# A change to a kernel

A Trainium2 kernel in raw Bass. Each change is traced through the code before it is run; then its result is given, and at the end why.

## The inputs

From the reference program:

~~~python
kernel_name = 'mk_decoder_preln_d1_seqx_r8_756cb6'
~~~

The reference program's inputs, by name, type and shape:

~~~text
x: float32 [4, 256, 256]
ctx_1024: float32 [4, 256, 128]
L0_attn_Wq: float32 [256, 2048]
L0_attn_Wk: float32 [256, 2048]
L0_attn_Wv: float32 [256, 2048]
L0_attn_Wb: float32 [256, 16]
L0_attn_bb: float32 [16]
L0_attn_Wg: float32 [256, 2048]
L0_attn_Wo: float32 [2048, 256]
L0_attn_qconv_w: float32 [2048, 4]
L0_attn_qconv_b: float32 [2048]
L0_attn_kconv_w: float32 [2048, 4]
L0_attn_kconv_b: float32 [2048]
L0_attn_qn_w: float32 [128]
L0_attn_qn_b: float32 [128]
L0_attn_kn_w: float32 [128]
L0_attn_kn_b: float32 [128]
L0_xattn_Wq: float32 [128, 128]
L0_xattn_bq: float32 [128]
L0_xattn_Wk: float32 [128, 128]
L0_xattn_bk: float32 [128]
L0_ffn_gate_weight: float32 [16, 256]
L0_ffn_e_score_correction_bias: float32 [16]
L0_ffn_gate_w: float32 [16, 128, 256]
L0_ffn_up_w: float32 [16, 128, 256]
L0_ffn_down_w: float32 [16, 256, 128]
L0_ffn_sh_gate_w: float32 [256, 256]
L0_ffn_sh_up_w: float32 [256, 256]
L0_ffn_sh_down_w: float32 [256, 256]
~~~

## The kernel

This version passes the check below. Parts that the changes do not touch are left out, as marked.

~~~python
import math
from contextlib import ExitStack
import concourse.bass as bass
from concourse import mybir
F32 = mybir.dt.float32
F32R = mybir.dt.float32r
I32 = mybir.dt.int32
ALU = mybir.AluOpType
ACT = mybir.ActivationFunctionType
AX = mybir.AxisListType
P = 128
B, L, D = 4, 256, 256
T = B * L
TT = T // P
KT = D // P
N = 512
NCH = T // N
BPC = N // L
H = 16
G = 4
NG = H // G
NP = H // 2
PW = 2 * P
RT = TT * 16
TAPS = 4
PRM = TAPS + 3
DW = L + P
E_ROUTED, E_SHARED = 16, 2
E_ALL = E_ROUTED + E_SHARED
EG = 4
EPG = E_ROUTED // EG
TOPK_GROUP, TOP_K = 2, 4
ROUTED_SCALE = 2.5
EPS = 1e-5
RSQRT_SEED = 1597463007.0
VERY_NEGATIVE = -3.0e38
C_HEAD = 10
def c_values(g, k):
    n = G * g + k if isinstance(g, int) else None
    if n is not None and n < 2:
        return 2 + 8 * n
    return g * (C_HEAD * G) + (C_HEAD * k - 2)
def c_project(g, k):
    last = isinstance(g, int) and G * g + k == H - 1
    return c_values(g, k) + (0 if last else 2)
def c_scores(g, k):
    first = isinstance(g, int) and G * g + k < 2
    return c_project(g, k) + (0 if first else 2)
def c_outputs(g, k):
    return c_scores(g, k) + B
def head(g, k):
    return (g + k // G if k // G else g), k % G
def has(g, k):
    return not isinstance(g, int) or 0 <= G * g + k < H
def units(g, k, per, more=0):
    return g * (G * per) + (k * per + more)
def uses(g, k, ring):
    return g * (G // ring) + (k // ring + 1)
class Steps:
    def __init__(self, eng, sem, body=0):
        self.eng, self.sem, self.n, self.g, self.body = eng, sem, 0, 0, body
    def did(self, ins):
        ins.then_inc(self.sem, 1)
        self.n += 1
        return self.n
    def after(self, n):
        if self.n and n:
            self.eng.wait_ge(self.sem, self.g * self.body + n)
    def enter(self, g):
        self.g, self.start = g, self.n
    def leave(self, rounds):
        assert self.n - self.start == self.body, (self.n - self.start, self.body)
        self.g, self.n = 0, self.n + self.body * (rounds - 1)
def decoder_layer(nc, x_in, ctx_in, xw_in, xb_in, wb_in, bb_in, w_in, prm_in, wv_in, wo_in,
                  rw_in, rb_in, ident_in, tie_in, out):
    obet_rows = nc.dram_tensor("obet_rows", [H, B * DW], F32).ap()
    route_rows = nc.dram_tensor("route_rows", [E_ROUTED, T], F32).ap()
    ctx = ExitStack()
    with ctx:
        def sb(name, cols, dt=F32, parts=P):
            return ctx.enter_context(nc.sbuf_tensor(name, [parts, cols], dt))
        def sem(name):
            return ctx.enter_context(nc.semaphore(name))
# ... lines 84 to 86 left out
        xT_hi = sb("xT_hi", KT * T, F32R)
        xT_lo = sb("xT_lo", KT * T, F32R)
        attT = sb("attT", KT * T)
        dmask = sb("dmask", B * DW)
# ... lines 91 to 120 left out
        xb = sb("xbias", 2)
        xT = qk
        ctxT = raw[:, 0:T]
        xw = raw[:, T:T + 2 * P]
# ... lines 125 to 127 left out
        wb = gate[:, 0:KT * H]
        bb = gate[0:H, 64:65]
        betaT = gate[0:H, 3 * T:4 * T]
        obetT = gate[0:H, T:T + B * DW]
# ... lines 132 to 140 left out
        more, same, before, tile_start = (raw[:, i * RT:(i + 1) * RT] for i in range(4))
# ... lines 142 to 149 left out
        wb_hi, wb_lo = act_hi[:, 0:KT * H], act_lo[:, 0:KT * H]
        def two(n, c):
            return slice(n % 2 * T + c * N, n % 2 * T + (c + 1) * N)
        def e_bank(n, c, j):
            return bank[6 + j] if isinstance(n, int) and n == 2 and c == 0 else e_ring[2 * c + j]
        def e_count(n, c):
            if isinstance(n, int) and n <= E_SHARED:
                return n + E_SHARED * c
            return n * NCH + (c + 1 - NCH)
        def weighted(n, c):
            if n <= E_SHARED:
                return prod[:, two(n, c)]
            o = n % 2 * 3 * T + c * N
            return gate[:, o:o + N]
        def early(n):
            return (wv_hi[:, 64:64 + 3 * D], wv_lo[:, 64:64 + 3 * D]) if n == 3 else (
                wo_hi[:, 0:3 * D], wo_lo[:, 0:3 * D])
        bank = [ctx.enter_context(nc.psum_tensor(f"bank{i}", [P, N], F32)) for i in range(8)]
        a_ring, t_ring, c_ring = bank[0:2], bank[2:6], bank[6:8]
        e_ring, y_acc = bank[0:4], bank[4:8]
        p_acc = bank[2:6]
        mix_acc = bank[4:8]
        energy = (bank[0], bank[1], bank[6], bank[7])
        att_units = (0, NCH, 1, NCH + 1)
        ld = {n: sem("ld_" + n) for n in
              ("const", "tie", "ctx", "beta", "router", "obet", "wo", "obet_rows", "route_rows", "out")}
        ld_x = [sem(f"ld_x{i}") for i in range(NCH)]
        ld_w = [sem(f"ld_w{i}") for i in range(2)]
        ld_down = [sem(f"ld_down{i}") for i in range(2)]
        ld_prm = [sem(f"ld_prm{i}") for i in range(G)]
        ld_wv = [sem(f"ld_wv{i}") for i in range(2)]
        ld_route = [sem(f"ld_route{i}") for i in range(2)]
        a_full, a_copied, gate_drained = sem("a_full"), sem("a_copied"), sem("gate_drained")
        t_full, t_drained = sem("t_full"), sem("t_drained")
        c_full, c_drained = sem("c_full"), sem("c_drained")
        w_hi_ready, w_lo_ready = sem("w_hi_ready"), sem("w_lo_ready")
        wv_hi_ready, wv_lo_ready = sem("wv_hi_ready"), sem("wv_lo_ready")
        down_hi_ready, down_lo_ready = sem("down_hi_ready"), sem("down_lo_ready")
        wo_hi_ready, wo_lo_ready = sem("wo_hi_ready"), sem("wo_lo_ready")
# ... lines 189 to 193 left out
        dve_step = sem("dve_step")
        ln_rstd, ln_norm_act, ln_norm_dve = sem("ln_rstd"), sem("ln_norm_act"), sem("ln_norm_dve")
        small_split = sem("small_split")
        ln_full, ln_out, ln_split = sem("ln_full"), sem("ln_out"), sem("ln_split")
        x_qk_full, x_qk_ready = sem("x_qk_full"), sem("x_qk_ready")
        x_energy, x_max, x_exp, x_recip = sem("x_energy"), sem("x_max"), sem("x_exp"), sem("x_recip")
        x_soft, x_attT_full, x_attT_ready = sem("x_soft"), sem("x_attT_full"), sem("x_attT_ready")
        x_mix_full, x_mixed = sem("x_mix_full"), sem("x_mixed")
        b_full, b_ready, b_tok_full, b_tok_ready = (
            sem("b_full"), sem("b_ready"), sem("b_tok_full"), sem("b_tok_ready"))
        b_lo_ready, r_lo_ready = sem("b_lo_ready"), sem("r_lo_ready")
        obet_ready, dmask_ready = sem("obet_ready"), sem("dmask_ready")
        r_full, r_score = sem("r_full"), sem("r_score")
        r_tok_full, r_tok_ready = sem("r_tok_full"), sem("r_tok_ready")
        r_ready, r_tr_full, r_tr_ready = sem("r_ready"), sem("r_tr_full"), sem("r_tr_ready")
        e_full, g_silu, u_prod = sem("e_full"), sem("g_silu"), sem("u_prod")
        e_weighted, e_hi, e_lo = sem("e_weighted"), sem("e_hi"), sem("e_lo")
        e_down = sem("e_down")
        y_full, y_added = sem("y_full"), sem("y_added")
        block = ctx.enter_context(nc.Block())
        @block.sync
        def _(sp):
            for c in range(NCH):
                sp.dma_start(x[:, c * T:(c + 1) * T], x_in[:, c * T:(c + 1) * T]).then_inc(ld_x[c], 16)
            sp.dma_start(xw, xw_in).then_inc(ld["ctx"], 16)
            sp.dma_start(ctxT, ctx_in).then_inc(ld["ctx"], 16)
            sp.dma_start(xb[:, :], xb_in).then_inc(ld["ctx"], 16)
            sp.dma_start(ident[:, :], ident_in).then_inc(ld["const"], 16)
            sp.dma_start(wb, wb_in).then_inc(ld["beta"], 16)
            sp.dma_start(bb, bb_in).then_inc(ld["beta"], 16)
            def load_weights(g, k):
                s = k % 2
                if not (isinstance(g, int) and G * g + k < 2):
                    sp.wait_ge(w_hi_ready, units(g, k, 1, -1))
                    sp.wait_ge(w_lo_ready, units(g, k, 1, -1))
                n = G * g + k
                sp.dma_start(w_raw[:, s * 3 * D:(s + 1) * 3 * D],
                             w_in[bass.ds(n, 1), :, :].rearrange("a p c -> (a p) c")).then_inc(ld_w[s], 16)
            def load_params(g, k):
                s = k % G
                if not (isinstance(g, int) and G * g + k < G):
                    sp.wait_ge(t_drained, units(g, k - G + 1, 8))
                n = G * g + k
                sp.dma_start(prm[:, s * 2 * PRM:(s + 1) * 2 * PRM],
                             prm_in[bass.ds(n, 1), :, :].rearrange("a p c -> (a p) c")).then_inc(ld_prm[s], 16)
            def load_obet(g, k):
                if not (isinstance(g, int) and G * g + k < 1):
                    sp.wait_ge(decay_ready, units(g, k, 1))
                n = G * g + k
                sp.dma_start(obet[:, :], obet_rows[bass.ds(n, 1), :].broadcast_to([P, B * DW])
                             ).then_inc(ld["obet"], 16)
            def load_values(pair, s):
                sp.dma_start(wv_raw[:, s * N:(s + 1) * N],
                             wv_in[bass.ds(pair, 1), :, :].rearrange("a p c -> (a p) c")).then_inc(ld_wv[s], 16)
            def load_projection(pair):
                if not (isinstance(pair, int) and pair == 0):
                    sp.wait_ge(wo_lo_ready, pair)
                sp.dma_start(wo_raw[:, :], wo_in[bass.ds(pair, 1), :, :].rearrange("a p c -> (a p) c")
                             ).then_inc(ld["wo"], 16)
            load_weights(0, 0)
            load_params(0, 0)
# ... lines 255 to 257 left out
            load_weights(0, 2)
            sp.dma_start(tie[:, :], tie_in).then_inc(ld["tie"], 16)
            sp.wait_ge(obet_ready, 2)
            sp.dma_start(obet_rows, obetT).then_inc(ld["obet_rows"], 16)
            sp.wait_ge(ld["obet_rows"], 16)
            load_obet(0, 0)
            def step(g, k):
# ... lines 265 to 285 left out
            def load_expert(n, s):
                m = n + (H - 1)
                sp.dma_start(w_raw[:, s * 3 * D:(s + 1) * 3 * D],
                             w_in[bass.ds(m, 1), :, :].rearrange("a p c -> (a p) c")).then_inc(ld_w[s], 16)
            sp.wait_ge(decay_ready, H)
            sp.dma_start(rw, rw_in).then_inc(ld["router"], 16)
            sp.dma_start(rb, rb_in.broadcast_to([P, E_ROUTED])).then_inc(ld["router"], 16)
            sp.wait_ge(w_lo_ready, H + 2)
            load_expert(4, 1)
# ... lines 295 to 297 left out
            sp.wait_ge(r_tr_ready, NCH)
            sp.dma_start(route_rows, routeT).then_inc(ld["route_rows"], 16)
            sp.wait_ge(ld["route_rows"], 16)
            def load_route(e, s):
                if not (isinstance(e, int) and e < 2):
                    sp.wait_ge(e_weighted, e * NCH - NCH)
                sp.dma_start(wbc[:, s * T:(s + 1) * T],
                             route_rows[bass.ds(e, 1), :].broadcast_to([P, T])).then_inc(ld_route[s], 16)
            def load_gate_up(n, s):
                sp.wait_ge(w_lo_ready, n + (H - 2))
                m = n + (H - 1)
                sp.dma_start(w_raw[:, s * 3 * D:s * 3 * D + 2 * D],
                             w_in[bass.ds(m, 1), :, 0:2 * D].rearrange("a p c -> (a p) c")).then_inc(ld_w[s], 16)
            def load_down(n, s):
                sp.wait_ge(down_lo_ready, n - 6)
                m = n + (H - 1)
                sp.dma_start(w_raw[:, s * 3 * D + 2 * D:(s + 1) * 3 * D],
                             w_in[bass.ds(m, 1), :, 2 * D:3 * D].rearrange("a p c -> (a p) c")
                             ).then_inc(ld_down[s], 16)
# ... lines 317 to 324 left out
            for u in range(TT // 2):
                sp.wait_ge(y_added, u + 1)
                sp.dma_start(out[:, u * N:(u + 1) * N], x[:, u * N:(u + 1) * N]).then_inc(ld["out"], 16)
            sp.wait_ge(ld["out"], 16 * (TT // 2))
        @block.gpsimd
        def _(pool):
            def split_low(g, k):
                s = k % 2
                pool.wait_ge(w_hi_ready, units(g, k, 1, 1))
                if not (isinstance(g, int) and G * g + k < 2):
                    pool.wait_ge(a_full, units(g, k - 1, 6))
                w = slice(s * 3 * D, (s + 1) * 3 * D)
                nc.gpsimd.tensor_tensor(w_lo[:, w], w_raw[:, w], w_hi[:, w].bitcast(F32),
                                        ALU.subtract).then_inc(w_lo_ready, 1)
            def low_values(pair, s):
                w = slice(s * N, (s + 1) * N)
                pool.wait_ge(wv_hi_ready, pair + 1)
                nc.gpsimd.tensor_tensor(wv_lo[:, w], wv_raw[:, w], wv_hi[:, w].bitcast(F32),
                                        ALU.subtract).then_inc(wv_lo_ready, 1)
            def last_tap(g, k, some):
                for u in some:
                    pool.wait_ge(taps_done, units(g, k, 4, u + 1))
                    y = conv_of[k % 2][:, u * N:(u + 1) * N].rearrange("p (b t) -> p b t", b=BPC)[:, :, TAPS - 1:L]
                    r = tap0[:, u * N:(u + 1) * N].rearrange("p (b t) -> p b t", b=BPC)[:, :, 0:L - TAPS + 1]
                    nc.gpsimd.tensor_tensor(y, r, y, ALU.add).then_inc(conv_done, 1)
            def gated_low(g, k, c):
                cc = slice(k % G * T + c * N, k % G * T + (c + 1) * N)
                pool.wait_ge(gated_hi_ready, units(g, k, NCH, c + 1))
                nc.gpsimd.tensor_tensor(gated_lo[:, cc], gated[:, c * N:(c + 1) * N], gated_hi[:, cc].bitcast(F32),
                                        ALU.subtract).then_inc(gated_lo_ready, 1)
            def low_projection(pair, s):
                w = slice(s * 2 * D, (s + 1) * 2 * D)
                pool.wait_ge(wo_hi_ready, pair + 1)
                nc.gpsimd.tensor_tensor(wo_lo[:, w], wo_raw[:, :], wo_hi[:, w].bitcast(F32),
                                        ALU.subtract).then_inc(wo_lo_ready, 1)
            pool.wait_ge(ln_rstd, NCH)
            split_low(0, 0)
            low_values(0, 0)
            split_low(0, 1)
            last_tap(0, 0, range(2 * NCH))
            def low_shared(g, k):
                if k % 2:
                    if has(g, k):
                        low_projection(g * 2 + k // 2, k // 2 % 2)
                elif has(g, k + 2):
                    low_values(g * 2 + (k // 2 + 1), (k // 2 + 1) % 2)
            last_tap(0, 1, (0,))
            split_low(0, 2)
            def step(g, k):
                pool.wait_ge(rstd_ready, units(g, k, 1, 1))
                if has(g, k - 1):
                    gated_low(*head(g, k - 1), 0)
# ... lines 377 to 397 left out
            def gate_up_low(n, s):
                w = slice(s * 3 * D, s * 3 * D + 2 * D)
                pool.wait_ge(w_hi_ready, n + H)
                nc.gpsimd.tensor_tensor(w_lo[:, w], w_raw[:, w], w_hi[:, w].bitcast(F32),
                                        ALU.subtract).then_inc(w_lo_ready, 1)
            def down_low(n, s):
                w = slice(s * 3 * D + 2 * D, (s + 1) * 3 * D)
                pool.wait_ge(down_hi_ready, n - 4)
                nc.gpsimd.tensor_tensor(w_lo[:, w], w_raw[:, w], w_hi[:, w].bitcast(F32),
                                        ALU.subtract).then_inc(down_lo_ready, 1)
            def early_low(n):
                hi, lo = early(n)
                s = 1 - n % 2
                pool.wait_ge(w_hi_ready, n + H)
                nc.gpsimd.tensor_tensor(lo, w_raw[:, s * 3 * D:(s + 1) * 3 * D], hi.bitcast(F32),
                                        ALU.subtract).then_inc(w_lo_ready, 1)
            def weigh(n, m, s, c):
                pool.wait_ge(u_prod, n * NCH + (c + 1 - NCH))
                if not (isinstance(n, int) and n < 5):
                    pool.wait_ge(e_hi, n * NCH + (c + 1 - 3 * NCH))
                    pool.wait_ge(e_lo, n * NCH + (c + 1 - 3 * NCH))
                nc.gpsimd.tensor_tensor(weighted(m, c), prod[:, two(m, c)],
                                        wbc[:, s * T + c * N:s * T + (c + 1) * N],
                                        ALU.mult).then_inc(e_weighted, 1)
            pool.wait_ge(x_mixed, 1)
            early_low(3)
            early_low(4)
            pool.wait_ge(r_ready, 1)
            gate_up_low(5, 0)
            gate_up_low(6, 1)
            def step(n, m, s, up=True, down=True):
                pool.wait_ge(ld_route[s], n * 8 - (1 + s) * 8)
                weigh(n, m, s, 0)
                if up:
                    gate_up_low(n + 1, 1 - s)
                weigh(n, m, s, 1)
                if down:
                    down_low(n, s)
# ... lines 436 to 445 left out
        def _(act):
            def half_norm(i, c):
                act.wait_ge(ln_rstd, NCH * i + c + 1)
                for t in (G * c, G * c + 1):
                    nc.scalar.activation(x_norm[:, t * D:(t + 1) * D], x[:, t * D:(t + 1) * D],
                                         ACT.Identity, scale=rstd[:, t:t + 1],
                                         bias=nmr[:, t:t + 1]).then_inc(ln_norm_act, 1)
            def half_out(i, c, dst):
                for kt in range(KT):
                    act.wait_ge(ln_full, (NCH * i + c) * KT + kt + 1)
                    nc.scalar.activation(dst[:, kt * T + c * N:kt * T + (c + 1) * N],
                                         bank[2 * c + kt][:, :], ACT.Copy).then_inc(ln_out, 1)
            def context_out(u):
                act.wait_ge(x_qk_full, u + 1)
                nc.scalar.activation(attT[:, u * N:(u + 1) * N], bank[4 + u][:, :], ACT.Identity,
                                     bias=xb[:, u // NCH:u // NCH + 1]).then_inc(x_qk_ready, 1)
            act.wait_ge(ld["beta"], 32)
            nc.scalar.activation(wb_hi, wb, ACT.Copy).then_inc(small_split, 1)
            def high(g, k):
                s = k % 2
                w = slice(s * 3 * D, (s + 1) * 3 * D)
                act.wait_ge(ld_w[s], uses(g, k, 2) * 16)
                if not (isinstance(g, int) and G * g + k < 2):
                    act.wait_ge(a_full, units(g, k - 1, 6))
                nc.scalar.activation(w_hi[:, w], w_raw[:, w], ACT.Copy).then_inc(w_hi_ready, 1)
            def high_values(g, k):
                s = (k // 2 + 1) % 2
                w = slice(s * N, (s + 1) * N)
                act.wait_ge(ld_wv[s], g * 16 + (16 if k == 0 else 32))
                if not (isinstance(g, int) and G * g + k < 2):
                    act.wait_ge(c_full, c_values(g, k - 2) + 2)
                nc.scalar.activation(wv_hi[:, w], wv_raw[:, w], ACT.Copy).then_inc(wv_hi_ready, 1)
            def first_taps(g, k, some):
                act.wait_ge(ld_prm[k % G], uses(g, k, G) * 16)
                for u in some:
                    act.wait_ge(a_full, units(g, k, 6, u + 1))
                    if not (isinstance(g, int) and G * g + k < 1):
                        act.wait_ge(conv_done, units(g, k - 1, 4, u + 1))
                    if not (isinstance(g, int) and G * g + k < 2):
                        act.wait_ge(t_full, units(g, k - 2, 8, u + 1))
                    o = (k % G) * 2 * PRM + (u // NCH) * PRM
                    nc.scalar.activation(conv_of[k % 2][:, u * N:(u + 1) * N], a_ring[u % 2][:, :], ACT.Identity,
                                         scale=prm[:, o + 3:o + 4], bias=prm[:, o + 4:o + 5])
                    nc.scalar.activation(tap0[:, u * N:(u + 1) * N], a_ring[u % 2][:, :], ACT.Copy,
                                         scale=prm[:, o:o + 1]).then_inc(a_copied, 1)
            def gates(g, k, some):
                if isinstance(g, int) and G * g + k == 1:
                    act.wait_ge(ld["obet_rows"], 16)
                for c in some:
                    act.wait_ge(a_full, units(g, k, 6, 4 + c + 1))
                    if not (isinstance(g, int) and G * g + k < G - 1):
                        act.wait_ge(c_full, c_scores(g, k - G + 1) + B)
                    nc.scalar.activation(gate[:, (k % G) * T + c * N:(k % G) * T + (c + 1) * N],
                                         a_ring[c % 2][:, :], ACT.Silu).then_inc(gate_drained, 1)
            def silu(g, k, some):
                for u in some:
                    act.wait_ge(conv_done, units(g, k, 4, u + 1))
                    c = conv_of[k % 2][:, u * N:(u + 1) * N]
                    nc.scalar.activation(c, c, ACT.Silu).then_inc(silu_done, 1)
# ... lines 505 to 515 left out
            def affine(g, k, some):
                for u in some:
                    o = (k % G) * 2 * PRM + (u // NCH) * PRM + TAPS + 1
                    act.wait_ge(t_full, units(g, k, 8, 4 + u + 1))
                    if not (isinstance(g, int) and G * g + k < 1):
                        act.wait_ge(c_full, c_scores(g, k - 1) + B)
                    nc.scalar.activation(qk[:, u * N:(u + 1) * N], t_ring[u][:, :], ACT.Identity,
                                         scale=prm[:, o:o + 1], bias=prm[:, o + 1:o + 2]).then_inc(t_drained, 1)
            def gated_high(g, k, c):
                cc = slice(k % G * T + c * N, k % G * T + (c + 1) * N)
                act.wait_ge(c_drained, c_outputs(g, k) + (c + 1))
                nc.scalar.activation(gated_hi[:, cc], gated[:, c * N:(c + 1) * N],
                                     ACT.Copy).then_inc(gated_hi_ready, 1)
            def high_projection(pair, s):
                w = slice(s * 2 * D, (s + 1) * 2 * D)
                act.wait_ge(ld["wo"], pair * 16 + 16)
                nc.scalar.activation(wo_hi[:, w], wo_raw[:, :], ACT.Copy).then_inc(wo_hi_ready, 1)
            high(0, 0)
            act.wait_ge(ld_wv[0], 16)
            nc.scalar.activation(wv_hi[:, 0:N], wv_raw[:, 0:N], ACT.Copy).then_inc(wv_hi_ready, 1)
            context_out(0)
            context_out(1)
            for c in range(NCH):
                half_norm(0, c)
            context_out(2)
            for c in range(NCH):
                half_out(0, c, xT_hi)
            context_out(3)
            high(0, 1)
            first_taps(0, 0, (0, 1))
            for c in range(NCH):
                act.wait_ge(b_full, c + 1)
                nc.scalar.activation(betaT[:, c * N:(c + 1) * N], bank[2 + c][0:H, :], ACT.Sigmoid,
                                     bias=bb).then_inc(b_ready, 1)
            first_taps(0, 0, (2, 3))
            gates(0, 0, range(NCH))
            first_taps(0, 1, (0, 1))
            silu(0, 0, range(2 * NCH))
            def shared_high(g, k):
                if k % 2:
                    high_projection(g * 2 + k // 2, k // 2)
                elif has(g, k + 2):
                    high_values(g, k)
            def context_exp(some):
                for t in some:
                    act.wait_ge(x_max, 2 * (t // 2) + 2)
                    nc.scalar.activation(att[:, t * L:(t + 1) * L],
                                         energy[t // 2][:, (t % 2) * L:(t % 2 + 1) * L], ACT.Exp,
                                         bias=small[:, t:t + 1],
                                         accum_out=small[:, TT + t:TT + t + 1]).then_inc(x_exp, 1)
            def context_soft(half):
                act.wait_ge(x_recip, half + 1)
                for t in range(half * G, (half + 1) * G):
                    nc.scalar.activation(att[:, t * L:(t + 1) * L], att[:, t * L:(t + 1) * L], ACT.Copy,
                                         scale=small[:, 2 * TT + t:2 * TT + t + 1]).then_inc(x_soft, 1)
            def context_att(half):
                for i, u in enumerate(att_units[2 * half:2 * half + 2], 2 * half):
                    act.wait_ge(x_attT_full, i + 1)
                    nc.scalar.activation(attT[:, u * N:(u + 1) * N], bank[i % 2][:, :],
                                         ACT.Copy).then_inc(x_attT_ready, 1)
            high(0, 2)
            silu(0, 1, (0,))
# ... lines 578 to 625 left out
            def early_high(n):
                hi, _ = early(n)
                s = 1 - n % 2
                act.wait_ge(ld_w[s], n * 8 + (8 * (H - 1 - s) + 16))
                if n == 3:
                    act.wait_ge(c_full, c_values(NG - 1, 2) + 2)
                else:
                    act.wait_ge(p_full, TT // 2)
                nc.scalar.activation(hi, w_raw[:, s * 3 * D:(s + 1) * 3 * D], ACT.Copy).then_inc(w_hi_ready, 1)
            def gate_up_high(n, s):
                act.wait_ge(ld_w[s], n * 8 + (8 * (H - 1 - s) + 16))
                if isinstance(n, int) and n < 7:
                    act.wait_ge(e_full, (n - 4) * 4)
                else:
                    act.wait_ge(e_full, n * 4 - 8)
                w = slice(s * 3 * D, s * 3 * D + 2 * D)
                nc.scalar.activation(w_hi[:, w], w_raw[:, w], ACT.Copy).then_inc(w_hi_ready, 1)
            def down_high(n, s):
                if not (isinstance(n, int) and n < 7):
                    act.wait_ge(ld_down[s], n * 8 - (40 + 8 * s))
                act.wait_ge(e_down, n - 2)
                w = slice(s * 3 * D + 2 * D, (s + 1) * 3 * D)
                nc.scalar.activation(w_hi[:, w], w_raw[:, w], ACT.Copy).then_inc(down_hi_ready, 1)
            def gate_silu(n, m, chunks=range(NCH)):
                for c in chunks:
                    act.wait_ge(e_full, e_count(n, c) * 2 - 1)
                    if not (isinstance(n, int) and n < 3):
                        act.wait_ge(u_prod, e_count(n - 2, c))
                    nc.scalar.activation(silu_g[:, two(m, c)], e_bank(n, c, 0)[:, :], ACT.Silu).then_inc(g_silu, 1)
            def act_high(n, m, chunks=range(NCH)):
                for c in chunks:
                    if m <= E_SHARED:
                        act.wait_ge(u_prod, e_count(n, c))
                    else:
                        act.wait_ge(e_weighted, n * NCH + (c + 1 - 3 * NCH))
                        act.wait_ge(e_down, n - 2)
                    nc.scalar.activation(act_hi[:, two(m, c)], weighted(m, c), ACT.Copy).then_inc(e_hi, 1)
# ... lines 663 to 683 left out
            def router_scores(c):
                act.wait_ge(r_full, c + 1)
                nc.scalar.activation(scoreT[:, c * N:(c + 1) * N], bank[4 + c][0:E_ROUTED, :],
                                     ACT.Sigmoid).then_inc(r_score, 1)
            router_scores(0)
            router_scores(1)
            act.wait_ge(r_tok_full, 1)
            nc.scalar.activation(score, bank[4][:, 0:TT * E_ROUTED], ACT.Copy).then_inc(r_tok_ready, 1)
            gate_silu(1, 1, (1,))
            act_high(1, 1, (1,))
# ... lines 694 to 698 left out
            for c in range(NCH):
                act.wait_ge(r_tr_full, c + 1)
                nc.scalar.activation(routeT[:, c * N:(c + 1) * N], e_ring[2 + c][0:E_ROUTED, :],
                                     ACT.Copy).then_inc(r_tr_ready, 1)
            def step(n, m, s, up=True):
                gate_silu(n, m)
                if up:
                    gate_up_high(n + 1, 1 - s)
                act_high(n, m)
                down_high(n, s)
# ... lines 709 to 721 left out
        def _(dve):
            steps = Steps(dve, dve_step, body=G * 15)
            def norm_factors(tiles, width, first=0):
                st = stats[:, 6 * first:6 * (first + tiles)].rearrange("p (t s) -> p s t", s=6)
                me, m2e, mo, m2o = st[:, 1, :], st[:, 2, :], st[:, 4, :], st[:, 5, :]
                c = slice(first, first + tiles)
                dif = steps.did(nc.vector.tensor_tensor(s_dif[:, c], me, mo, ALU.subtract))
                nc.vector.tensor_tensor(s_var[:, c], m2e, m2o, ALU.add)
                steps.after(dif)
                a = steps.did(nc.vector.scalar_tensor_tensor(
                    out=s_t[:, c], in0=s_dif[:, c], scalar=width / 4.0, in1=s_dif[:, c],
                    op0=ALU.mult, op1=ALU.mult))
                nc.vector.tensor_tensor(s_sum[:, c], me, mo, ALU.add)
                steps.after(a)
                a = steps.did(nc.vector.scalar_tensor_tensor(
                    out=s_var[:, c], in0=s_var[:, c], scalar=width * EPS, in1=s_t[:, c],
                    op0=ALU.add, op1=ALU.add))
                steps.after(a)
                a = steps.did(nc.vector.tensor_scalar(
                    s_y[:, c].bitcast(I32), s_var[:, c].bitcast(I32), -0.5,
                    RSQRT_SEED + 0.5 * math.log2(width) * 2 ** 23, ALU.mult, ALU.add))
                def square_times(factor):
                    steps.after(a)
                    b = steps.did(nc.vector.tensor_tensor(s_t[:, c], s_y[:, c], s_y[:, c], ALU.mult))
                    steps.after(b)
                    b = steps.did(nc.vector.scalar_tensor_tensor(
                        out=s_t[:, c], in0=s_t[:, c], scalar=factor / width, in1=s_var[:, c],
                        op0=ALU.mult, op1=ALU.mult))
                    steps.after(b)
                third = math.sqrt(3.0 / 8.0)
                square_times(third)
                a = steps.did(nc.vector.scalar_tensor_tensor(
                    out=s_t[:, c], in0=s_t[:, c], scalar=-10.0 / 3.0 * third, in1=s_t[:, c],
                    op0=ALU.add, op1=ALU.mult))
                steps.after(a)
                a = steps.did(nc.vector.scalar_tensor_tensor(
                    out=s_y[:, c], in0=s_t[:, c], scalar=15.0 / 8.0, in1=s_y[:, c],
                    op0=ALU.add, op1=ALU.mult))
                square_times(-0.5)
                a = steps.did(nc.vector.scalar_tensor_tensor(
                    out=rstd[:, c], in0=s_t[:, c], scalar=1.5, in1=s_y[:, c],
                    op0=ALU.add, op1=ALU.mult))
                steps.after(a)
                return nc.vector.scalar_tensor_tensor(
                    out=nmr[:, c], in0=s_sum[:, c], scalar=-0.5, in1=rstd[:, c],
                    op0=ALU.mult, op1=ALU.mult)
            def x_stats(t):
                return nc.vector.bn_stats(stats[:, 6 * t:6 * t + 6], x[:, t * D:(t + 1) * D])
            def half_norm(i, c):
                dve.wait_ge(ln_rstd, NCH * i + c + 1)
                for t in (G * c + 2, G * c + 3):
                    nc.vector.tensor_scalar(x_norm[:, t * D:(t + 1) * D], x[:, t * D:(t + 1) * D],
                                            rstd[:, t:t + 1], nmr[:, t:t + 1], ALU.mult,
                                            ALU.add).then_inc(ln_norm_dve, 1)
            def half_low(i, c):
                for kt in range(KT):
                    cc = slice(kt * T + c * N, kt * T + (c + 1) * N)
                    dve.wait_ge(ln_out, (NCH * i + c) * KT + kt + 1)
                    nc.vector.tensor_tensor(xT_lo[:, cc], bank[2 * c + kt][:, :], xT_hi[:, cc].bitcast(F32),
                                            ALU.subtract).then_inc(ln_split, 1)
            obet_zero = steps.did(nc.vector.memset(obetT, 0.0))
            a = steps.did(nc.vector.memset(dmask[:, :], 0.0))
            for t in range(TT):
                dve.wait_ge(ld_x[t // G], 16)
                ins = x_stats(t)
            steps.after(steps.did(ins))
            norm_factors(TT, D).then_inc(ln_rstd, NCH)
            for c in range(NCH):
                half_norm(0, c)
            dve.wait_ge(ld["const"], 16)
            steps.after(a)
            dm = dmask[:, :].rearrange("p (b c) -> p b c", b=B)
            for b in range(B):
                nc.vector.tensor_copy(dm[:, b, 0:P], ident[:, :])
                ins = nc.vector.tensor_copy(dm[:, b, L:L + P], ident[:, :])
            ins.then_inc(dmask_ready, 1)
            for c in range(NCH):
                half_low(0, c)
            dve.wait_ge(small_split, 1)
            nc.vector.tensor_tensor(wb_lo, wb, wb_hi.bitcast(F32), ALU.subtract).then_inc(b_lo_ready, 1)
            def context_max(e):
                dve.wait_ge(x_energy, e + 1)
                for t in (2 * e, 2 * e + 1):
                    nc.vector.tensor_reduce(small[:, t:t + 1], energy[e][:, (t % 2) * L:(t % 2 + 1) * L],
                                            op=ALU.max, axis=AX.X, negate=True).then_inc(x_max, 1)
            def context_recip(half):
                dve.wait_ge(x_exp, G * (half + 1))
                t = slice(G * half, G * (half + 1))
                nc.vector.reciprocal(small[:, 2 * TT:3 * TT][:, t], small[:, TT:2 * TT][:, t]).then_inc(x_recip, 1)
            bt_v = beta_tok[:, :].rearrange("p (t h) -> p t h", t=TT)
            def scale_values(at, h, s, units, first=0):
                for i, u in enumerate(units, first):
# ... lines 814 to 820 left out
            def head_decay(g, k):
                dve.wait_ge(ld["obet"], units(g, k, 16, 16))
                if not (isinstance(g, int) and G * g + k < 1):
                    dve.wait_ge(c_drained, c_scores(g, k - 1) + B)
                nc.vector.tensor_tensor_scan(decay[:, :], obet[:, :],
                                             dmask[:, :], 0.0, ALU.mult, ALU.add).then_inc(decay_ready, 1)
            def head_stats(g, k, some):
                for u in some:
                    dve.wait_ge(t_full, units(g, k, 8, u + 1))
                    for i in range(G):
                        t = u * G + i
                        ins = nc.vector.bn_stats(stats[:, 6 * t:6 * t + 6], t_ring[u][:, i * P:(i + 1) * P])
                    if u == 2 * NCH - 1:
                        ins.then_inc(stats_ready, 1)
            def head_factors(g, k):
                if not (isinstance(g, int) and G * g + k < 1):
                    dve.wait_ge(t_drained, units(g, k - 1, 8, 4))
                dve.wait_ge(stats_ready, units(g, k, 1, 1))
                norm_factors(2 * TT, P).then_inc(rstd_ready, 1)
            def taps(g, k, u):
                o = (k % G) * 2 * PRM + (u // NCH) * PRM
                dve.wait_ge(ld_prm[k % G], uses(g, k, G) * 16)
                dve.wait_ge(a_copied, units(g, k, 4, u + 1))
                for back in (1, 2):
                    y = conv_of[k % 2][:, u * N:(u + 1) * N].rearrange("p (b t) -> p b t", b=BPC)[:, :, back:L]
                    r = a_ring[u % 2][:, :].rearrange("p (b t) -> p b t", b=BPC)[:, :, 0:L - back]
                    ins = nc.vector.scalar_tensor_tensor(
                        out=y, in0=r, scalar=prm[:, o + 3 - back:o + 4 - back], in1=y,
                        op0=ALU.mult, op1=ALU.add)
                    if back == 1:
                        steps.after(steps.did(ins))
                    else:
                        ins.then_inc(taps_done, 1)
            def decayed(g, k, some):
                dve.wait_ge(decay_ready, units(g, k, 1, 1))
                for b in some:
                    dve.wait_ge(c_full, c_scores(g, k) + (b + 1))
                    bb_ = slice(b * DW, (b + 1) * DW)
                    nc.vector.tensor_tensor(probs[:, bb_], c_ring[b % 2][:, 0:DW], decay[:, bb_],
                                            ALU.mult).then_inc(c_drained, 1)
            def gated_out(g, k, c):
                dve.wait_ge(gate_drained, units(g, k, NCH, NCH))
                dve.wait_ge(c_full, c_outputs(g, k) + (c + 1))
                if not (isinstance(g, int) and G * g + k < 1):
                    dve.wait_ge(gated_lo_ready, units(g, k, NCH, c - 1))
                nc.vector.tensor_tensor(gated[:, c * N:(c + 1) * N], c_ring[c % 2][:, :],
                                        gate[:, k * T + c * N:k * T + (c + 1) * N],
                                        ALU.mult).then_inc(c_drained, 1)
            def add_projection(at, i, u):
                dve.wait_ge(c_full, at + (i + 1))
                xs = x[:, u * N:(u + 1) * N]
                nc.vector.tensor_tensor(xs, c_ring[u % 2][:, :], xs, ALU.add).then_inc(c_drained, 1)
            taps(0, 0, 0)
            taps(0, 0, 1)
            dve.wait_ge(b_ready, NCH)
            steps.after(obet_zero)
            bt = betaT.rearrange("h (b t) -> h b t", b=B)
            ob = obetT.rearrange("h (b c) -> h b c", b=B)
            nc.vector.tensor_scalar(ob[:, :, 1:L], bt[:, :, 1:L], -1.0, 1.0, ALU.mult,
                                    ALU.add).then_inc(obet_ready, 1)
            nc.vector.tensor_scalar(ob[:, :, L + 1:DW], bt[:, :, P + 1:L], -1.0, 1.0, ALU.mult,
                                    ALU.add).then_inc(obet_ready, 1)
            taps(0, 0, 2)
            taps(0, 0, 3)
            dve.wait_ge(b_tok_full, 1)
            nc.vector.tensor_copy(beta_tok[:, :], bank[2][:, 0:TT * H]).then_inc(b_tok_ready, 1)
            dve.wait_ge(b_tok_ready, 1)
            taps(0, 1, 0)
# ... lines 889 to 891 left out
            def scale_unit(g, k, i):
                scale_values(c_values(g, k), g * G + (k + k % 2), (k + 1) // 2 % 2, (2 - 2 * (k % 2) + i,), i)
            def add_unit(g, k, i):
                add_projection(c_project(g, k), i, 2 * (k % 2) + i)
# ... lines 896 to 952 left out
            def norm_half(i, c):
                norm_factors(G, D, G * c).then_inc(ln_rstd, 1)
                half_norm(i, c)
            gated_out(g, k, 0)
# ... lines 957 to 964 left out
            norm_half(1, 1)
            dve.wait_ge(small_split, 2)
            nc.vector.tensor_tensor(rw_lo, rw, rw_hi.bitcast(F32), ALU.subtract).then_inc(r_lo_ready, 1)
            add_stats((0, 1), x_mix_full, mix_acc, x_mixed)
            norm_half(2, 0)
# ... lines 970 to 984 left out
            def act_low(n, m, chunks=range(NCH)):
                for c in chunks:
                    dve.wait_ge(e_hi, n * NCH + (c + 1 - NCH))
                    nc.vector.tensor_tensor(act_lo[:, two(m, c)], weighted(m, c),
                                            act_hi[:, two(m, c)].bitcast(F32),
                                            ALU.subtract).then_inc(e_lo, 1)
# ... lines 991 to 993 left out
            def by_tile(ap):
                return ap.rearrange("p (t e) -> p t e", t=TT)
            def spread(ap, n):
                return ap.unsqueeze(2).broadcast_to([P, TT, n])
            def op(*instructions):
                steps.after(steps.did(instructions[-1]))
# ... lines 1000 to 1077 left out
        def _(pe):
            def mm(o, l, r, start, stop):
                return nc.tensor.matmul(o, l, r, start=start, stop=stop)
            def mm3(o, l_hi, l_lo, r_hi, r_lo, start, stop, loose=False):
                nc.tensor.matmul(o, l_hi, r_lo, start=start, stop=False, skip_group_check=loose)
                nc.tensor.matmul(o, l_lo, r_hi, start=False, stop=False, skip_group_check=loose)
                return nc.tensor.matmul(o, l_hi, r_hi, start=False, stop=stop, skip_group_check=loose)
            def half_transpose(i, c):
                pe.wait_ge(ln_norm_act, 2 * (NCH * i + c + 1))
                pe.wait_ge(ln_norm_dve, 2 * (NCH * i + c + 1))
                for kt in range(KT):
                    for j in range(G):
                        t = c * G + j
                        ins = nc.tensor.transpose(bank[2 * c + kt][:, j * P:(j + 1) * P],
                                                  x_norm[:, t * D + kt * P:t * D + (kt + 1) * P], ident[:, :])
                    ins.then_inc(ln_full, 1)
            def context_qk(u):
                pe.wait_ge(ld["ctx"], 48)
                s, c = divmod(u, NCH)
                mm(bank[4 + u][:, :], xw[:, s * P:(s + 1) * P], ctxT[:, c * N:(c + 1) * N],
                   True, True).then_inc(x_qk_full, 1)
            context_qk(0)
            context_qk(1)
            pe.wait_ge(ld["const"], 16)
            context_qk(2)
            for c in range(NCH):
                half_transpose(0, c)
            context_qk(3)
            def energies(b):
                if b < 2:
                    pe.wait_ge(gate_drained, NCH * (H - 1) + b + 1)
                else:
                    pe.wait_ge(c_drained, c_outputs(NG - 1, G - 1) + b - 1)
                for t in (2 * b, 2 * b + 1):
                    ins = mm(energy[b][:, (t % 2) * L:(t % 2 + 1) * L], qctx[:, t * P:(t + 1) * P],
                             kctx[:, b * L:(b + 1) * L], True, True)
                ins.then_inc(x_energy, 1)
            def context_weights(c):
                pe.wait_ge(x_soft, G * (c + 1))
                for i in (2 * c, 2 * c + 1):
# ... lines 1118 to 1128 left out
            def beta_logits():
                pe.wait_ge(b_lo_ready, 1)
                for c in range(NCH):
                    for kt in range(KT):
                        w = slice(kt * H, (kt + 1) * H)
                        ins = mm3(bank[2 + c][0:H, :], wb_hi[:, w], wb_lo[:, w],
                                  xs_(xT_hi, kt, c * N, (c + 1) * N), xs_(xT_lo, kt, c * N, (c + 1) * N),
                                  kt == 0, kt == KT - 1)
                    ins.then_inc(b_full, 1)
            def beta_tokens():
                pe.wait_ge(b_ready, NCH)
                for t in range(TT):
                    ins = nc.tensor.transpose(bank[2][:, t * H:(t + 1) * H], betaT[:, t * P:(t + 1) * P],
                                              ident[0:H, 0:H])
                ins.then_inc(b_tok_full, 1)
            def xs_(t_, kt, a, b):
                return t_[:, kt * T + a:kt * T + b]
# ... lines 1146 to 1158 left out
            def project_in(g, k, what, chunks=range(NCH)):
                s = k % 2
                if what == 0:
                    pe.wait_ge(w_lo_ready, units(g, k, 1, 1))
                for c in chunks:
                    u = what * NCH + c
                    if u >= 2:
                        pe.wait_ge(taps_done, units(g, k, 4, u - 1))
                    elif not (isinstance(g, int) and G * g + k < 1):
                        pe.wait_ge(gate_drained, units(g, k - 1, NCH, u + 1))
                    for kt in range(KT):
                        o = s * 3 * D + what * D + kt * P
                        ins = mm3(a_ring[c % 2][:, :], w_hi[:, o:o + P], w_lo[:, o:o + P],
                                  xs_(xT_hi, kt, c * N, (c + 1) * N), xs_(xT_lo, kt, c * N, (c + 1) * N),
                                  kt == 0, kt == KT - 1)
                    ins.then_inc(a_full, 1)
# ... lines 1175 to 1185 left out
            def to_features(g, k, some):
                for u in some:
                    pe.wait_ge(t_drained, units(g, k, 8, u + 1))
                    for i in range(G):
                        t = u * G + i
                        ins = nc.tensor.transpose(t_ring[u][:, i * P:(i + 1) * P], tok[:, t * P:(t + 1) * P],
                                                  ident[:, :])
                    ins.then_inc(t_full, 1)
            def scores(g, k, some):
                for b in some:
                    pe.wait_ge(t_drained, units(g, k, 8, 7 + b // BPC))
                    pe.wait_ge(c_drained, c_scores(g, k) + (b - 1))
                    q0, k0 = b * L, T + b * L
                    mm(c_ring[b % 2][:, 0:L], qk[:, k0:k0 + P], qk[:, q0:q0 + L], True, True)
                    mm(c_ring[b % 2][:, L:DW], qk[:, k0 + P:k0 + L], qk[:, q0 + P:q0 + L],
                       True, True).then_inc(c_full, 1)
# ... lines 1202 to 1238 left out
                    if h == 0:
                        mm3(o, gated_hi[:, gt], gated_lo[:, gt], wo_hi[:, w], wo_lo[:, w], j == 0, False,
                            loose=True)
                    else:
                        ins = nc.tensor.matmul(o, gated[:, t * P:(t + 1) * P], wo_raw[:, D:2 * D],
                                               start=False, stop=True, skip_group_check=True)
                        if j:
                            ins.then_inc(p_full, 1)
            pe.wait_ge(ln_split, KT)
            project_in(0, 0, 0, (0,))
            pe.wait_ge(ln_split, KT * NCH)
            project_in(0, 0, 0, (1,))
            beta_logits()
            project_in(0, 0, 1)
            beta_tokens()
            project_in(0, 0, 2)
            project_in(0, 1, 0)
            pe.wait_ge(x_qk_ready, 2 * NCH)
            values_of(0, 0, (0, 1), 1)
            pe.wait_ge(b_tok_ready, 1)
            to_tokens(0, 0, range(2 * NCH))
            def values_unit(g, k, i):
                values_of(c_values(g, k), (k + 1) // 2 % 2, (2 - 2 * (k % 2) + i,), g * 2 + ((k + 1) // 2 + 1), i)
            project_in(0, 1, 1, (0,))
            project_in(0, 1, 1, (1,))
# ... lines 1264 to 1352 left out
            def router_logits(c):
                pe.wait_ge(r_lo_ready, 1)
                for kt in range(KT):
                    w = slice(kt * H, (kt + 1) * H)
                    ins = mm3(bank[4 + c][0:E_ROUTED, :], rw_hi[:, w], rw_lo[:, w],
                              xs_(xT_hi, kt, c * N, (c + 1) * N), xs_(xT_lo, kt, c * N, (c + 1) * N),
                              kt == 0, kt == KT - 1)
                ins.then_inc(r_full, 1)
# ... lines 1361 to 1438 left out
def kernel(**inputs):
# ... lines 1440 to 1443 left out
    def tiles(w):
        return w.reshape(KT, P, -1).transpose(1, 0, 2)
    def tokens(v):
        return v.reshape(TT, P, D).transpose(1, 0, 2).reshape(P, TT * D)
# ... lines 1448 to 1458 left out
    def up(w):
        return w.reshape(-1, P, KT, P).transpose(0, 3, 2, 1).reshape(-1, P, D)
# ... lines 1461 to 1471 left out
        "wb": tiles(a["L0_attn_Wb"]).reshape(P, KT * H),
# ... lines 1473 to 1481 left out
    args = [nc.dram_tensor(k, v.shape, mybir.dt.from_np(v.dtype), kind="ExternalInput").ap()
            for k, v in arrays.items()]
    out = nc.dram_tensor("out_x", [P, TT * D], F32, kind="ExternalOutput").ap()
# ... lines 1485 to 1489 left out
~~~

## The check

Each version is built for the chip and then run in the instruction-level simulator with its race detector on. The run must end, and the outputs must be finite and agree with the reference within bounds. A version can fail by a data race, a semaphore race, a deadlock, NaN or inf, wrong values, a read of memory that it has not written, or a refusal by the build. The simulator fills memory that was never written with NaN and refuses most reads of bytes that still belong to an earlier tile. The race detector takes semaphore waits and drains, with what follows from them, as order. Queue order serves between TensorE's matmuls and transposes, except in the row-tile case below; on another engine it does not order a compute instruction's write after an earlier compute instruction's read, whatever the distance. It also counts as data races, when nothing orders them, two engines on one PSUM bank and 32-partition quadrant, reads included; two matmuls from different row tiles of one tiling mode into one bank and quadrant; and two Pool instructions in which different Q7 cores both read or both write the same 16 partitions, the cores being counted from each operand's start partition. A wait on an engine's compute instruction covers its earlier compute instructions. Most reads of SBUF or PSUM bytes last written under another tensor's name are refused, padding included.

## Change 1, to the kernel above

~~~diff
--- before.py
+++ after.py
@@ -203,6 +203,7 @@
             sem("b_full"), sem("b_ready"), sem("b_tok_full"), sem("b_tok_ready"))
         b_lo_ready, r_lo_ready = sem("b_lo_ready"), sem("r_lo_ready")
         obet_ready, dmask_ready = sem("obet_ready"), sem("dmask_ready")
+        zeros_ready = sem("zeros_ready")
         r_full, r_score = sem("r_full"), sem("r_score")
         r_tok_full, r_tok_ready = sem("r_tok_full"), sem("r_tok_ready")
         r_ready, r_tr_full, r_tr_ready = sem("r_ready"), sem("r_tr_full"), sem("r_tr_ready")
@@ -213,11 +214,8 @@
         block = ctx.enter_context(nc.Block())
         @block.sync
         def _(sp):
-            for c in range(NCH):
-                sp.dma_start(x[:, c * T:(c + 1) * T], x_in[:, c * T:(c + 1) * T]).then_inc(ld_x[c], 16)
-            sp.dma_start(xw, xw_in).then_inc(ld["ctx"], 16)
-            sp.dma_start(ctxT, ctx_in).then_inc(ld["ctx"], 16)
-            sp.dma_start(xb[:, :], xb_in).then_inc(ld["ctx"], 16)
+            for u in range(TT // 2):
+                sp.dma_start(x[:, u * N:(u + 1) * N], x_in[:, u * N:(u + 1) * N]).then_inc(ld_x[u // 2], 16)
             sp.dma_start(ident[:, :], ident_in).then_inc(ld["const"], 16)
             sp.dma_start(wb, wb_in).then_inc(ld["beta"], 16)
             sp.dma_start(bb, bb_in).then_inc(ld["beta"], 16)
@@ -357,7 +355,9 @@
                 pool.wait_ge(wo_hi_ready, pair + 1)
                 nc.gpsimd.tensor_tensor(wo_lo[:, w], wo_raw[:, :], wo_hi[:, w].bitcast(F32),
                                         ALU.subtract).then_inc(wo_lo_ready, 1)
-            pool.wait_ge(ln_rstd, NCH)
+            nc.gpsimd.memset(dmask[:, :], 0.0).then_inc(zeros_ready, 1)
+            nc.gpsimd.memset(obetT, 0.0).then_inc(zeros_ready, 1)
+            pool.wait_ge(ln_norm_dve, 2 * NCH)
             split_low(0, 0)
             low_values(0, 0)
             split_low(0, 1)
@@ -459,8 +459,9 @@
                 act.wait_ge(x_qk_full, u + 1)
                 nc.scalar.activation(attT[:, u * N:(u + 1) * N], bank[4 + u][:, :], ACT.Identity,
                                      bias=xb[:, u // NCH:u // NCH + 1]).then_inc(x_qk_ready, 1)
-            act.wait_ge(ld["beta"], 32)
-            nc.scalar.activation(wb_hi, wb, ACT.Copy).then_inc(small_split, 1)
+            act.dma_start(xw, xw_in).then_inc(ld["ctx"], 16)
+            act.dma_start(ctxT, ctx_in).then_inc(ld["ctx"], 16)
+            act.dma_start(xb[:, :], xb_in).then_inc(ld["ctx"], 16)
             def high(g, k):
                 s = k % 2
                 w = slice(s * 3 * D, (s + 1) * 3 * D)
@@ -531,18 +532,21 @@
                 act.wait_ge(ld["wo"], pair * 16 + 16)
                 nc.scalar.activation(wo_hi[:, w], wo_raw[:, :], ACT.Copy).then_inc(wo_hi_ready, 1)
             high(0, 0)
+            for c in range(NCH):
+                half_norm(0, c)
+            for c in range(NCH):
+                half_out(0, c, xT_hi)
             act.wait_ge(ld_wv[0], 16)
             nc.scalar.activation(wv_hi[:, 0:N], wv_raw[:, 0:N], ACT.Copy).then_inc(wv_hi_ready, 1)
+            act.wait_ge(ld["beta"], 32)
+            nc.scalar.activation(wb_hi, wb, ACT.Copy).then_inc(small_split, 1)
+            first_taps(0, 0, (0,))
             context_out(0)
             context_out(1)
-            for c in range(NCH):
-                half_norm(0, c)
+            first_taps(0, 0, (1,))
             context_out(2)
-            for c in range(NCH):
-                half_out(0, c, xT_hi)
             context_out(3)
             high(0, 1)
-            first_taps(0, 0, (0, 1))
             for c in range(NCH):
                 act.wait_ge(b_full, c + 1)
                 nc.scalar.activation(betaT[:, c * N:(c + 1) * N], bank[2 + c][0:H, :], ACT.Sigmoid,
@@ -779,26 +783,24 @@
                     dve.wait_ge(ln_out, (NCH * i + c) * KT + kt + 1)
                     nc.vector.tensor_tensor(xT_lo[:, cc], bank[2 * c + kt][:, :], xT_hi[:, cc].bitcast(F32),
                                             ALU.subtract).then_inc(ln_split, 1)
-            obet_zero = steps.did(nc.vector.memset(obetT, 0.0))
-            a = steps.did(nc.vector.memset(dmask[:, :], 0.0))
             for t in range(TT):
-                dve.wait_ge(ld_x[t // G], 16)
+                dve.wait_ge(ld_x[t // G], 16 * (t % G // 2 + 1))
                 ins = x_stats(t)
             steps.after(steps.did(ins))
             norm_factors(TT, D).then_inc(ln_rstd, NCH)
             for c in range(NCH):
                 half_norm(0, c)
+            for c in range(NCH):
+                half_low(0, c)
+            dve.wait_ge(small_split, 1)
+            nc.vector.tensor_tensor(wb_lo, wb, wb_hi.bitcast(F32), ALU.subtract).then_inc(b_lo_ready, 1)
             dve.wait_ge(ld["const"], 16)
-            steps.after(a)
+            dve.wait_ge(zeros_ready, 1)
             dm = dmask[:, :].rearrange("p (b c) -> p b c", b=B)
             for b in range(B):
                 nc.vector.tensor_copy(dm[:, b, 0:P], ident[:, :])
                 ins = nc.vector.tensor_copy(dm[:, b, L:L + P], ident[:, :])
             ins.then_inc(dmask_ready, 1)
-            for c in range(NCH):
-                half_low(0, c)
-            dve.wait_ge(small_split, 1)
-            nc.vector.tensor_tensor(wb_lo, wb, wb_hi.bitcast(F32), ALU.subtract).then_inc(b_lo_ready, 1)
             def context_max(e):
                 dve.wait_ge(x_energy, e + 1)
                 for t in (2 * e, 2 * e + 1):
@@ -873,7 +875,7 @@
             taps(0, 0, 0)
             taps(0, 0, 1)
             dve.wait_ge(b_ready, NCH)
-            steps.after(obet_zero)
+            dve.wait_ge(zeros_ready, 2)
             bt = betaT.rearrange("h (b t) -> h b t", b=B)
             ob = obetT.rearrange("h (b c) -> h b c", b=B)
             nc.vector.tensor_scalar(ob[:, :, 1:L], bt[:, :, 1:L], -1.0, 1.0, ALU.mult,
@@ -1099,10 +1101,9 @@
             context_qk(0)
             context_qk(1)
             pe.wait_ge(ld["const"], 16)
-            context_qk(2)
             for c in range(NCH):
                 half_transpose(0, c)
-            context_qk(3)
+            context_qk(2)
             def energies(b):
                 if b < 2:
                     pe.wait_ge(gate_drained, NCH * (H - 1) + b + 1)
@@ -1248,6 +1249,7 @@
             project_in(0, 0, 0, (0,))
             pe.wait_ge(ln_split, KT * NCH)
             project_in(0, 0, 0, (1,))
+            context_qk(3)
             beta_logits()
             project_in(0, 0, 1)
             beta_tokens()
~~~

### Trace

1. Hunks in the diff's order.
 - `zeros_ready`: one new semaphore.
 - SP: x arrives in four DMAs of N=512 columns on `ld_x[u // 2]`, formerly two DMAs of 1024 columns on one semaphore each. The three `ld["ctx"]` loads leave SP.
 - Pool: memsets of `dmask` and `obetT`, each adding 1 to `zeros_ready`; the first wait becomes `ln_norm_dve` at 2*NCH=4.
 - ACT: issues the three ctx DMAs first. The `wb_hi` copy moves after `half_out` and the `wv_hi` copy; `first_taps(0, 0, ...)` units 0 and 1 interleave with `context_out`.
 - DVE: memsets gone; the x wait becomes `16 * (t % G // 2 + 1)`; `half_low` and `wb_lo` move before the `dmask` copies; two `steps.after` become `zeros_ready` waits at 1 and 2.
 - PE: `context_qk(2)` goes after both `half_transpose` calls, `context_qk(3)` after `project_in(0, 0, 0, (1,))`.

2. Columns of x. TT=8, so u runs 0..3 and writes 0:512, 512:1024, 1024:1536, 1536:2048. Tile t covers t*256:(t+1)*256, so u=0 carries tiles 0 and 1, u=1 tiles 2 and 3, u=2 tiles 4 and 5, u=3 tiles 6 and 7. `ld_x[0]` gets u=0,1 and `ld_x[1]` gets u=2,3. Waits: t=0,1 on `ld_x[0]` at 16; t=2,3 at 32; t=4,5 on `ld_x[1]` at 16; t=6,7 at 32. Coverage and final totals agree: every byte is loaded and no wait asks for more than 32.

3. Is the wait at 16 met only by the u=0 DMA? SP issues u=0 and u=1 back to back: the loop body has only `sp.dma_start(...).then_inc(ld_x[u // 2], 16)`, with no wait. The Trainium skill's page "DMA: Bandwidth & Descriptors" says that a DMA's 16 increments are separate +1 writes from engines that finish independently, and that two DMAs in flight on one semaphore can fill each other's count. Here 128 partitions give k=16 for both. With u=0 finished on 15 engines and u=1 already finished on one, `ld_x[0]` is 16 while a share of tiles 0 and 1 is outstanding.

4. Does SP queue order close it? The same page says that completion is not FIFO per issuing engine. Nothing between the two DMAs waits for the first. `dve.wait_ge(ld_x[0], 16)` at t=0 can therefore be met by increments from either DMA, with the same at t=4 on `ld_x[1]`. The increments of u=1 are not ordered after that wait. This stays open.

5. How do other multi-load semaphores compare? `ld["ctx"]` collects three loads but PE waits for 48, the total; `ld["beta"]` is waited at 32, also the total. In those a full sum leaves no ambiguity. In the old code each `ld_x[c]` had one DMA and a wait at 16, also the total. `load_weights(0, 2)` reuses `ld_w[0]`, but first waits on `w_hi_ready` at `units(0, 2, 1, -1)` = 1, which the ACT copy raises after its own wait on `ld_w[0]`. So the new intermediate wait differs in kind.

6. Zeroing. `dmask` is memset by Pool first, then `obetT`; DVE waits `zeros_ready` 1 before its copies into `dmask` and 2 before `tensor_scalar` into `ob`. Can 1 be met by the wrong increment? Both come from the one Pool queue, where the page "PSUM — Partial Sum Buffer" states strict FIFO, and a wait on a later instruction covers the earlier. `obetT` occupies gate columns 1024:2560 on 16 partitions; `wb` is 0:32, `bb` column 64, `betaT` 3072:4096, so no overlap. Both memsets target SBUF, legal for Pool. Closed.

7. Pool's new wait. `ln_norm_dve` gets 2 per `half_norm` on DVE, so 4 after both halves. DVE waits `ln_rstd` before them, so 4 implies the former `ln_rstd` 2. DVE's path there needs only x, so no cycle.

8. Could ACT and PE wait on each other? ACT issues the ctx DMAs without a wait, then `high(0, 0)`, `half_norm`, `half_out`. PE does `context_qk(0)`, `context_qk(1)`, the transposes (`ln_norm_act` and `ln_norm_dve` 2 then 4), `context_qk(2)`, then waits `ln_split` 2 and 4. DVE supplies those from `half_low` after `ln_out` 1..4. `w_lo_ready` comes from `split_low(0, 0)`. Then `a_full` 1 and 2 feed `first_taps` units 0 and 1; `context_qk(3)` needs only `ld["ctx"]` 48, already seen. `beta_logits` needs `b_lo_ready`, from DVE after `small_split` 1, which ACT raises before `first_taps`. No cycle.

9. PSUM. `project_in` chunk 0 writes bank 0, whose transposes are drained once `ln_split` reaches 2; chunk 1 writes bank 1, and `beta_logits` banks 2 and 3 come after `ln_split` 4. `context_qk(2)` and `(3)` use banks 6 and 7 while `context_out` reads banks 4 to 7 under `x_qk_full` u+1. PE order 0,1,2,3 matches that count. Clean.

10. Does the earlier `first_taps` overwrite what `context_qk(3)` still reads? `ctxT` is `raw[:, 0:T]`; where `conv_of` and `tap0` live is left out, so this is not decided here. `half_low` before the `dmask` copies touches other named buffers, and `dmask_ready` is still raised after the last copy.

11. Weighing. The zeroing hand-over, the reordered PE work and the ACT order close on printed lines. The shared `ld_x` semaphores do not: at t=0, the first x wait of DVE, a count of 16 can mix two unordered DMAs. It is also a possible early read of x by `bn_stats`, but the broken link is the semaphore wait itself, so the forecast is a semaphore race, ahead of a plain data race.

Verdict before the run: it fails with a semaphore race (chance of passing: 6 in 100).

### Result

The version failed with a semaphore race.

~~~text
SemaphoreRace: DVE (I-2569) waits for semaphore $110 ld_x0 >= 16, which can be met by SP (I-52) (incremented it to 16) and also by SP (I-53) (incremented it to 32): on hardware the wait may pass after either.
~~~

## Trying a fix

Steps 3 and 4 found it: I-52 is the u=0 load, I-53 the u=1 load, and `ld_x0 >= 16` is the t=0 wait. `ld_x[1]` has the same slip at t=4. Each of the four loads needs its own semaphore.

~~~diff
--- before.py
+++ after.py
@@ -174,5 +174,5 @@
         ld = {n: sem("ld_" + n) for n in
               ("const", "tie", "ctx", "beta", "router", "obet", "wo", "obet_rows", "route_rows", "out")}
-        ld_x = [sem(f"ld_x{i}") for i in range(NCH)]
+        ld_x = [sem(f"ld_x{i}") for i in range(TT // 2)]
         ld_w = [sem(f"ld_w{i}") for i in range(2)]
         ld_down = [sem(f"ld_down{i}") for i in range(2)]
@@ -216,5 +216,5 @@
         def _(sp):
             for u in range(TT // 2):
-                sp.dma_start(x[:, u * N:(u + 1) * N], x_in[:, u * N:(u + 1) * N]).then_inc(ld_x[u // 2], 16)
+                sp.dma_start(x[:, u * N:(u + 1) * N], x_in[:, u * N:(u + 1) * N]).then_inc(ld_x[u], 16)
             sp.dma_start(ident[:, :], ident_in).then_inc(ld["const"], 16)
             sp.dma_start(wb, wb_in).then_inc(ld["beta"], 16)
@@ -785,5 +785,5 @@
                                             ALU.subtract).then_inc(ln_split, 1)
             for t in range(TT):
-                dve.wait_ge(ld_x[t // G], 16 * (t % G // 2 + 1))
+                dve.wait_ge(ld_x[t // 2], 16)
                 ins = x_stats(t)
             steps.after(steps.did(ins))
~~~

Load u alone raises `ld_x[u]` to 16, and tiles 2u and 2u+1 wait for that full count, so no other DMA can meet the wait. Two more semaphores should fit. The remaining risk is a hidden data race: `first_taps` unit 1 now precedes `context_qk(3)`, and if `conv_of` or `tap0` lies in `raw`, its write could meet the read of `ctxT`. A pass remains likelier. Chance of passing: 77 in 100.

The patched version passed the check.

The run confirms that one semaphore per x load clears the race; the patched version was not run on a chip. The patch cures the fault and gives up nothing of the change, costing two more semaphores. The forecast's "`first_taps` unit 1 now precedes `context_qk(3)`" is wrong: both follow `a_full` 2, and no printed wait orders the two. Its worry about `conv_of` and `tap0` guessed at left-out lines.

## Why change 1 failed

The deciding rule is on the Trainium skill's page "DMA: Bandwidth & Descriptors": a DMA's 16 increments arrive separately, and a count shows that a DMA's data has landed only if the other increments in flight cannot reach it without that DMA's full 16. Before the change each `ld_x[c]` had one load, so 16 was the total. A chip would be exposed too: the page reports stale partitions from this pattern, so `bn_stats` could read x before it lands (not run).

The trace in hindsight. The forecast was right. Steps 3 and 4 decided it, by asking whether 16 could be reached without u=0 having finished and by ruling out SP queue order; step 5 rightly separates waits at the total from the intermediate one. Step 10 rested on left-out lines, the place of `conv_of` and `tap0`. Step 11 is therefore wrong that the ACT order and the reordered PE work close on printed lines: step 10 had left the order of `first_taps` and `context_qk(3)` open. The patched version keeps the earlier `first_taps`, the moved `context_qk(3)` and the Pool memsets unchanged, so the check accepts those places; that settles nothing about a chip.

To carry over. When several DMAs share one semaphore, check every wait below the total: unless each increment that the wait does not count is ordered after the wait, or after the increments that it counts, give the DMAs semaphores of their own or let the reader wait for the full sum.
